# A change to a kernel

A Trainium2 kernel in raw Bass. Each change is traced through the code before it is run; then its result is given, and at the end why.

## The inputs

From the reference program:

~~~python
kernel_name = 'mk_seq_preln_d2_jaxref_r8_31c526'
~~~

The reference program's inputs, by name, type and shape:

~~~text
L0_attn_x: float32 [2, 1024, 128]
L0_attn_Wq: float32 [128, 128]
L0_attn_bq: float32 [128]
L0_attn_Wk: float32 [128, 128]
L0_attn_bk: float32 [128]
L0_attn_Wv: float32 [128, 128]
L0_attn_bv: float32 [128]
L0_attn_Wo: float32 [128, 128]
L0_attn_bo: float32 [128]
L0_ffn_w_gate: float32 [352, 128]
L0_ffn_w_up: float32 [352, 128]
L0_ffn_w_down: float32 [128, 352]
L1_attn_log_A: float32 [128, 32]
L1_attn_B_w: float32 [32, 128]
L1_attn_B_b: float32 [32]
L1_attn_C_w: float32 [32, 128]
L1_attn_C_b: float32 [32]
L1_attn_D_skip: float32 [128]
L1_attn_dt_w: float32 [128, 128]
L1_attn_dt_b: float32 [128]
L1_ffn_gate_w: float32 [128, 8]
L1_ffn_w1: float32 [8, 128, 512]
L1_ffn_b1: float32 [8, 512]
L1_ffn_w2: float32 [8, 512, 128]
L1_ffn_b2: float32 [8, 128]
~~~

## The kernel

This version passes the check below. Parts that the changes do not touch are left out, as marked.

~~~python
from contextlib import ExitStack
import numpy as np
import concourse.bass as bass
from concourse import mybir
F32 = mybir.dt.float32
BF16 = mybir.dt.bfloat16
F32R = mybir.dt.float32r
I32 = mybir.dt.int32
ALU = mybir.AluOpType
ACT = mybir.ActivationFunctionType
AX = mybir.AxisListType
P = 128
BATCH = 2
SEQ = 1024
TOKENS = BATCH * SEQ
D = 128
TILES = TOKENS // P
BANK = 512
CHUNKS = TOKENS // BANK
EPS = 1e-5
HEADS = 16
HD = D // HEADS
QUAD = 4
PASSES = BATCH * HEADS // QUAD
QC = QUAD * HD
KT = SEQ // P
PARTS = 3
PROD = PARTS * PARTS * HD
ROWS = 96
ATT_SCALE = 1.0 / float(np.sqrt(np.float32(HD)))
VW = 16
STEPS = 2 * KT
MAX_TILES = 2
SETS = 3
# ... lines 35 to 38 left out
FFN = 352
# ... lines 40 to 42 left out
NSTATE = 32
EXPERTS = 8
# ... lines 45 to 49 left out
def build_kernel(nc, i, out):
    ctx = ExitStack()
    def sb(name, shape, dt=F32):
        return ctx.enter_context(nc.sbuf_tensor(name, shape, dt))
    def sem(name):
        return ctx.enter_context(nc.semaphore(name))
    with ctx:
        ps = ctx.enter_context(nc.psum_tensor("ps", [P, 8, BANK], F32))
        x = sb("x", [P, TILES, D])
        xc = sb("xc", [P, TILES, D])
        sq = sb("sq", [P, TILES, D])
# ... lines 61 to 74 left out
        sel_b = sb("sel_b", [P, NSTATE], BF16)
        wgate = sb("wgate", [P, EXPERTS])
        b1r = sb("b1r", [EXPERTS * HT, P])
        b2 = sb("b2", [EXPERTS, D])
        tri = sb("tri", [P, EXPERTS, EXPERTS])
        ssm_t = sb("ssm_t", [P, 3, D])
        b1t = sb("b1t", [P, (EXPERTS + 2) * HT])
        b1_now = sb("b1_now", [P, 2, HT])
        phase = ExitStack()
        def sb(name, shape, dt=F32):
            return phase.enter_context(nc.sbuf_tensor(name, shape, dt))
        w4 = sb("w4", [P, 4, D])
        perm = sb("perm", [P, 2, P])
        cos = sb("cos", [P, SEQ])
        sin = sb("sin", [P, SEQ])
        rot = sb("rot", [P, 2, 3, BANK])
        rest = sb("rest", [P, 2, BANK])
        parts = sb("parts", [P, CHUNKS, PARTS, BANK], BF16)
# ... lines 93 to 98 stand in the diff
        wt = sb("wt", [P, 6, D])
        bqk = sb("bqk", [P, 2])
        bperm = sb("bperm", [P, 2, 2])
# ... lines 102 to 112 stand in the diff
        fe = sb("fe", [P, 2, QMAX])
        fblk = sb("fblk", [P, 2, 3, QMAX // QB])
        hid = sb("hid", [P, 2, QMAX])
        hid_q = sb("hid_q", [P, 2, QMAX])
        hid_t = sb("hid_t", [P, 3, BANK])
        gu = sb("gu", [P, 2, 2, QMAX])
        phase.close()
        dbx = sb("dbx", [P, RING, SEQ])
        hst = sb("hst", [P, RING, SEQ])
        cbr = sb("cbr", [P, RING, SEQ])
        hc = sb("hc", [P, RING, SEQ])
        ln_u = sb("ln_u", [P, SEQ])
        a_neg = sb("a_neg", [P, NSTATE])
        dt = sb("dt", [P, TOKENS])
        dtx = sb("dtx", [P, TOKENS])
        zt = sb("zt", [P, TOKENS])
        bc32 = sb("bc32", [P, 2, TOKENS])
        bcp = sb("bcp", [P, TOKENS], BF16)
# ... lines 131 to 136 left out
        act_t = sb("act_t", [P, 2, HT, BANK])
        act_h = sb("act_h", [P, 2, HT, BANK], F32R)
        act_l = sb("act_l", [P, 2, HT, BANK], F32R)
        gate = sb("gate", [P, 2, TOKENS])
        term = sb("term", [P, BANK])
# ... lines 142 to 151 left out
        q_dram = nc.dram_tensor("q_dram", (PASSES, 2, PARTS, QC, BANK), BF16, kind="Internal").ap()
        k_dram = nc.dram_tensor("k_dram", (PASSES, 2, PARTS, QC, BANK), BF16, kind="Internal").ap()
        o_dram = nc.dram_tensor("o_dram", (PASSES, P, SEQ), F32, kind="Internal").ap()
        c_dram = nc.dram_tensor("c_dram", (EXPERTS, TOKENS), F32, kind="Internal").ap()
        s_dram = nc.dram_tensor("s_dram", (BATCH, NSTATE, SEQ), F32, kind="Internal").ap()
        r_dram = nc.dram_tensor("r_dram", (BATCH, HEADS, SEQ), F32, kind="Internal").ap()
# ... lines 158 to 162 left out
        s_rstd = sem("s_rstd")
        s_normed = sem("s_normed")
        s_turned = sem("s_turned")
        s_xt = sem("s_xt")
        s_v1 = sem("s_v1")
        s_p1 = sem("s_p1")
        s_wt_ps = sem("s_wt_ps")
        s_wt = sem("s_wt")
        s_proj = sem("s_proj")
        s_rope_read = sem("s_rope_read")
        s_rope = sem("s_rope")
        s_part1 = sem("s_part1")
        s_rest = sem("s_rest")
        s_part2 = sem("s_part2")
        s_part3 = sem("s_part3")
        s_parts_out = [sem(f"s_parts_out{n}") for n in range(CHUNKS)]
        s_v_ps = sem("s_v_ps")
        s_v = sem("s_v")
# ... lines 181 to 186 stand in the diff
        s_nrow = [sem(f"s_nrow{n}") for n in range(2)]
        s_st = sem("s_st")
        s_exp = sem("s_exp")
        s_pv = sem("s_pv")
        s_o = sem("s_o")
        s_o_out = [sem(f"s_o_out{n}") for n in range(2)]
        s_vq = sem("s_vq")
        s_od = [sem(f"s_od{n}") for n in range(2)]
        s_num = sem("s_num")
        s_rden = sem("s_rden")
        s_ready = sem("s_ready")
        s_att = sem("s_att")
        s_y = sem("s_y")
        s_res = sem("s_res")
        s_out = sem("s_out")
        s_wf = sem("s_wf")
        s_wfz = sem("s_wfz")
        s_quant = sem("s_quant")
# ... lines 205 to 232 left out
        s_c_out = [sem(f"s_c_out{n}") for n in range(BATCH)]
# ... lines 234 to 252 left out
        s_mstep = sem("s_mstep")
# ... lines 254 to 274 left out
        def bc(ap2, n):
            return ap2.unsqueeze(2).to_broadcast([ap2.shape[0], ap2.shape[1], n])
        def abar(slot):
            return ps[:, 2 + 2 * (slot % 2):4 + 2 * (slot % 2), :].rearrange("p k t -> p (k t)")
        def norm_dve_a(k, h):
            a, b = h * TILES // 2, (h + 1) * TILES // 2
            dve_step(nc.vector.tensor_reduce(stat[:, 0, a:b], x[:, a:b, :], AX.X, ALU.add))
# ... lines 282 to 286 left out
        def norm_dve_var(k, h):
            a, b = h * TILES // 2, (h + 1) * TILES // 2
            nc.vector.wait_ge(s_squared, 2 * k + h + 1)
            nc.vector.tensor_reduce(stat[:, 2, a:b], sq[:, a:b, :], AX.X, ALU.add).then_inc(s_var, 1)
# ... lines 291 to 300 left out
        def norm_act(k, h):
# ... lines 302 to 308 left out
            nc.scalar.activation(sq[:, a:b, :], xc[:, a:b, :], ACT.Square).then_inc(s_squared, 1)
# ... lines 310 to 317 left out
        def turn_pe(k, g, bank=None):
# ... lines 319 to 322 left out
            for j in range(4):
                mm = nc.tensor.transpose(ps[:, bank, j * P:(j + 1) * P], xc[:, 4 * g + j, :], ident[:])
            mm.then_inc(s_turned, 1)
        def turn_act(k, g, bank=None):
# ... lines 327 to 330 left out
            if k == 3:
                nc.scalar.wait_ge(s_skip, BATCH)
            nc.scalar.activation(xt[:, g * BANK:(g + 1) * BANK], ps[:, bank, :], ACT.Copy).then_inc(s_xt, 1)
# ... lines 334 to 339 left out
        def quant(n, src, dst, ready, free=None, scaled=None, before_last=None):
# ... lines 341 to 344 left out
            if n >= 2:
                nc.vector.wait_ge(s_quant, n - 1)
            dve_step(nc.vector.tensor_reduce(blk[:, 0], blocks(src), AX.X, ALU.max, apply_absolute_value=True))
            dve_step(nc.vector.tensor_scalar(blk[:, 1], blk[:, 0], 1.0 / 6.0, 1e-12, ALU.mult, ALU.max))
            dve_step(nc.vector.reciprocal(blk[:, 2], blk[:, 1]))
            dve_step(nc.vector.scalar_tensor_tensor(blocks(q), blocks(src), BELOW, bc(blk[:, 2], QB), ALU.mult, ALU.mult))
            if scaled:
                scaled()
            dve_step(nc.vector.tensor_scalar(e.bitcast(I32), q.bitcast(I32), EXP_BITS, HALF_BIT,
                                             ALU.bitwise_and, ALU.bitwise_or))
            dve_step(nc.vector.tensor_scalar(e, e, 1.5, 2.0 ** 22, ALU.max, ALU.mult))
            dve_step(nc.vector.tensor_tensor(q, q, e, ALU.add))
            dve_step(nc.vector.tensor_tensor(q, q, e, ALU.subtract))
            if before_last:
                before_last()
            if free:
                nc.vector.wait_ge(*free)
            nc.vector.tensor_tensor(blocks(dst), blocks(q), bc(blk[:, 1], QB), ALU.mult).then_inc(s_quant, 1)
# ... lines 363 to 368 stand in the diff
            for h in range(2):
                sp.dma_start(x[:, 8 * h:8 * h + 8, :], xv[:, 8 * h:8 * h + 8, :]).then_inc(s_x[h], 16)
            sp.dma_start(ident[:], i["ident"]).then_inc(s_const, 16)
            for n, w in enumerate(("Wq", "Wk", "Wv", "Wo")):
                sp.dma_start(w4[:, n, :], i["L0_attn_" + w]).then_inc(s_const, 16)
            sp.dma_start(perm[:], i["perm"].rearrange("n p c -> p n c")).then_inc(s_const, 16)
            for n, b in enumerate(("bq", "bk")):
                sp.dma_start(bqk[:, n:n + 1], i["L0_attn_" + b].rearrange("(p o) -> p o", o=1)).then_inc(s_const, 16)
            sp.dma_start(cos[:], i["cos"]).then_inc(s_const, 16)
            sp.dma_start(sin[:], i["sin"]).then_inc(s_const, 16)
            for b, t in (("bv", bv_all), ("bo", bo_all)):
                sp.dma_start(t[:], i["L0_attn_" + b].rearrange("(o c) -> o c", o=1).to_broadcast([P, D])).then_inc(s_const, 16)
            sp.wait_ge(s_fill, 1)
            for n in range(SETS):
                for k, t in enumerate((qs[n], ks[n])):
                    sp.dma_start(t[PROD:ROWS].rearrange("n f (a h) t -> n (f a) (h t)", h=2), fill[:, k]).then_inc(s_set, 16)
            sp.wait_ge(s_wfz, 1)
            for n, w in enumerate(("gate", "up")):
# ... lines 387 to 392 left out
            sp.dma_start(wdt[:], i["L1_attn_dt_w"]).then_inc(s_w34, 16)
            sp.dma_start(cols[:, 0:1], col("dt_b")).then_inc(s_w34, 16)
            sp.dma_start(cols[:, 3:4], col("D_skip")).then_inc(s_w34, 16)
            for n in range(4):
                rows = slice(NSTATE * n, NSTATE * (n + 1))
                for m, w in enumerate("BC"):
                    sp.dma_start(wbc[rows, m], i[f"L1_attn_{w}_w"]).then_inc(s_w34, 16)
                    sp.dma_start(cols[rows, 1 + m:2 + m], col(w + "_b")).then_inc(s_w34, 16)
            sp.dma_start(log_a[:], i["L1_attn_log_A"]).then_inc(s_w34, 16)
            sp.dma_start(sel[:], i["sel"]).then_inc(s_w34, 16)
            sp.dma_start(wgate[:], i["L1_ffn_gate_w"]).then_inc(s_w34, 16)
            sp.dma_start(b1r[:], i["L1_ffn_b1"].rearrange("e (h p) -> (e h) p", p=P)).then_inc(s_w34, 16)
            sp.dma_start(b2[:], i["L1_ffn_b2"]).then_inc(s_w34, 16)
            sp.dma_start(tri[:], i["tri"]).then_inc(s_w34, 16)
            def store_parts(u):
                c, kind = divmod(u, 2)
                sp.wait_ge(s_part3, u + 1)
                dst = (q_dram, k_dram)[kind]
# ... lines 411 to 416 stand in the diff
                        "o n (d h) t -> (o n d) (h t)", h=QUAD).unsqueeze(1).to_broadcast([PARTS * HD, PARTS, QUAD * BANK])).then_inc(s_qk[p], 16)
                    for a in range(PARTS):
                        sp.dma_start(ks[p][HD * PARTS * a:HD * PARTS * (a + 1), f], k_dram[bass.ds(it, 1), f].rearrange(
                            "o n (d h) t -> d (o n) (h t)", h=QUAD)).then_inc(s_qk[p], 16)
                sp.dma_start(qs[p][PROD:PROD + 2], fill[0:16, 0, 0:BANK]).then_inc(s_qk[p], 16)
            def store_maxima(it, p, half):
                sp.wait_ge(s_nmax, 2 * it + half + 1)
                for z in range(4):
                    sp.dma_start(
                        qs[p][PROD:PROD + 2, half].rearrange("n h (q t) -> n (h q) t", t=P)[:, :, 32 * z:32 * z + 32],
                        nmax_t[32 * z:32 * z + 32, half, :]).then_inc(s_nrow[half], 16)
            def store_out(it, half):
                sp.wait_ge(s_o, 2 * it + half + 2)
                sp.dma_start(o_dram[bass.ds(it, 1), :, half * BANK:(half + 1) * BANK].rearrange("o r t -> (o r) t"),
                             o_sb[:, half, :]).then_inc(s_o_out[half], 16)
            for u in range(CHUNKS):
                store_parts(u)
            for n in range(CHUNKS):
# ... lines 435 to 440 stand in the diff
            for n in range(CHUNKS):
                sp.wait_ge(s_parts_out[n], 16 * QUAD * 2)
            store_maxima(0, 0, 0)
            store_maxima(0, 0, 1)
            def one_pass(it, p, more, again=None):
                if more:
                    store_maxima(it + 1, (p + 1) % SETS, 0)
# ... lines 448 to 453 stand in the diff
                    store_maxima(it + 1, (p + 1) % SETS, 1)
            def load_out(b):
                sp.wait_ge(s_o_out[0], 16 * (4 * b + 4 + 1))
                sp.wait_ge(s_o_out[1], 16 * (4 * b + 4 + 1))
                rows = o_dram[4 * b:4 * b + 4].rearrange("q (h r) t -> (q h) r t", r=32)
                sp.dma_start(den[:, b], rows[:, HD]).then_inc(s_od[b], 16)
                sp.dma_start(num[:, b * SEQ:(b + 1) * SEQ], rows[:, 0:HD]).then_inc(s_num, 16)
                sp.wait_ge(s_rden, b + 1)
                sp.dma_start(r_dram[b].rearrange("h (c t) -> (h c) t", c=P // HEADS), den[:, b]).then_inc(s_od[b], 16)
                sp.wait_ge(s_od[b], 32)
                sp.dma_start(rden[:, b], r_dram[b].unsqueeze(1).to_broadcast([HEADS, HD, SEQ])).then_inc(s_num, 16)
                sp.wait_ge(s_num, 32 * (b + 1))
                sp.sem_inc(s_ready, 1)
            with sp.Fori(0, PASSES // SETS) as r:
                for p in range(SETS):
                    one_pass(SETS * r + p, p, True, (SETS * r + p + SETS) % PASSES)
            load_out(0)
            one_pass(PASSES - 2, 0, True)
            one_pass(PASSES - 1, 1, False)
            load_out(1)
            def load_expert(e, p):
                sp.dma_start(w12[p][:, 0], i["L1_ffn_w1"][bass.ds(e, 1)].rearrange("o c h -> c (o h)")).then_inc(s_w12[p], 16)
                sp.dma_start(w12[p][:, 1].rearrange("p (t c) -> p t c", c=D),
                             i["L1_ffn_w2"][bass.ds(e, 1)].rearrange("o (t p) c -> p (o t) c", p=P)).then_inc(s_w12[p], 16)
            def load_gate(e, p):
                sp.dma_start(gate[:, p], c_dram[bass.ds(e, 1)].to_broadcast([P, TOKENS])).then_inc(s_gate[p], 16)
# ... lines 480 to 482 left out
            def load_c(b, n, slot):
                m = NSTATE * b + n
                if not (isinstance(m, int) and m < RING):
                    sp.wait_ge(s_hc, m - RING + 1)
                sp.dma_start(cbr[:, slot], s_dram[b, bass.ds(n, 1)].to_broadcast([P, SEQ])).then_inc(s_c[slot], 16)
            for b in range(BATCH):
                sp.wait_ge(s_bc, 4 * (b + 1))
                sp.dma_start(s_dram[b], bc32[0:NSTATE, 1, b * SEQ:(b + 1) * SEQ]).then_inc(s_c_out[b], 16)
# ... lines 491 to 495 left out
            for b in range(BATCH):
# ... lines 497 to 515 left out
        def _(pool):
# ... lines 517 to 523 left out
            for n in range(SETS):
# ... lines 525 to 540 left out
            def values(it, p):
                nc.gpsimd.tensor_copy(vq[p][:, :, :, 0:HD], v[:, bass.ds(it, 1)].rearrange(
                    "p o k (h d) -> p (o k) h d", d=HD)).then_inc(s_vq, 1)
            pool.wait_ge(s_v, 4)
            for p in range(SETS):
                values(p, p)
            with pool.Fori(1, PASSES // SETS) as r:
                for p in range(SETS):
                    pool.wait_ge(s_pv, STEPS * (SETS * (r - 1) + p + 1))
                    values(SETS * r + p, p)
            for p in range(PASSES % SETS):
                pool.wait_ge(s_pv, STEPS * (SETS * (PASSES // SETS - 1) + p + 1))
                values(PASSES - PASSES % SETS + p, p)
# ... lines 554 to 557 left out
            def outflow(b, n, slot, turn):
# ... lines 559 to 561 left out
                if not (isinstance(m, int) and m < RING):
                    pool.wait_ge(s_y3, m - RING + 1)
                nc.gpsimd.tensor_tensor(hc[:, slot], hst[:, slot], cbr[:, slot], ALU.mult).then_inc(s_hc, 1)
            for b in range(BATCH):
# ... lines 566 to 571 left out
            def split_weights(e, p):
                pool.wait_ge(s_w12[p], 16 * (e + 2 - p))
                nc.gpsimd.tensor_tensor(w12_h[:, p], w12[p], zero[:].unsqueeze(2).to_broadcast([P, 2, HIDDEN]),
# ... lines 575 to 577 left out
            pool.wait_ge(s_hc, BATCH * NSTATE)
            pool.wait_ge(s_skip, BATCH)
# ... lines 580 to 589 left out
        def _(act):
# ... lines 591 to 601 left out
            for u in range(2 * CHUNKS):
                b = u % 2
                act.wait_ge(s_rope, u + 1)
                if u >= CHUNKS:
                    act.wait_ge(s_parts_out[u % CHUNKS], 16 * QUAD)
# ... lines 607 to 613 left out
            def one_pass(it, first, between={}):
                for s in range(STEPS):
                    if s in between:
                        between[s]()
                    for j in range(4):
                        n = 4 * s + j
                        if j == 0 and s >= 2:
                            act.wait_ge(s_pv, STEPS * it + s - 1)
                        act.wait_ge(s_st, 4 * STEPS * it + n + 1)
                        nc.scalar.activation(prob[:, n % 8], ps[:, 4 + (first + n) % 3], ACT.Exp,
                                             scale=ATT_SCALE).then_inc(s_exp, 1)
                    if s == KT:
                        evacuate(it, 0)
                evacuate(it, 1)
            def evacuate(it, half):
                act.wait_ge(s_pv, STEPS * it + KT * (half + 1))
                act.wait_ge(s_o_out[half], 16 * (it + 1))
                nc.scalar.activation(o_sb[:, half], ps[:, 7], ACT.Copy).then_inc(s_o, 1)
            for half in range(2):
                act.sem_inc(s_o_out[half], 16)
            with act.Fori(0, PASSES // SETS) as r:
                for p in range(SETS):
                    one_pass(SETS * r + p, 4 * STEPS * p)
            one_pass(PASSES - 2, 0)
# ... lines 638 to 642 left out
            def turned_x(g, bank):
                act.wait_ge(s_turned, 4 + g + 1)
                act.wait_ge(s_v_ps, 4)
                nc.scalar.activation(xt[:, g * BANK:(g + 1) * BANK], ps[:, bank, :], ACT.Copy).then_inc(s_xt, 1)
            def turned_hidden(g):
                for j in range(3):
                    rows = min(P, FFN - j * P)
# ... lines 650 to 652 left out
                    nc.scalar.activation(hid_t[0:rows, j], ps[0:rows, 4 + j], ACT.Copy).then_inc(s_ht, 1)
            def evacuated(p):
                g, m = divmod(p, 2)
                w = slice(m * 2 * FFN, (m + 1) * 2 * FFN)
# ... lines 657 to 664 left out
            one_pass(PASSES - 1, 4 * STEPS, {
# ... lines 666 to 687 left out
            def z_projected(c):
                w = slice(c * BANK, (c + 1) * BANK)
                act.wait_ge(s_zps, 3 * c + 1)
                nc.scalar.activation(zt[:, w], ps[:, 3], ACT.Identity, bias=cols[:, 0:1]).then_inc(s_z, 1)
            def softplus_exp(b):
                w = slice(b * SEQ, (b + 1) * SEQ)
# ... lines 694 to 697 left out
            def first_parts(b):
                w = slice(b * SEQ, (b + 1) * SEQ)
                act.wait_ge(s_bc, 4 * (b + 1))
                nc.scalar.activation(bcp[:, w], bc32[:, 0, w], ACT.Copy).then_inc(s_bp, 1)
            def softplus_ln(b):
                w = slice(b * SEQ, (b + 1) * SEQ)
# ... lines 704 to 707 left out
            def second_parts(b):
                w = slice(b * SEQ, (b + 1) * SEQ)
# ... lines 710 to 723 left out
            def factors(b, n, slot):
                m = NSTATE * b + n
                if not (isinstance(m, int) and m < 2):
                    act.wait_ge(s_scan, m - 1)
                nc.scalar.activation(abar(slot), dt[:, b * SEQ:(b + 1) * SEQ], ACT.Exp,
                                     scale=a_neg[:, bass.ds(n, 1)]).then_inc(s_abar, 1)
# ... lines 730 to 732 left out
            for b in range(BATCH):
# ... lines 734 to 742 left out
            def turn_and_round(g):
                turn_act(3, g)
                nc.scalar.activation(xh[:, g * BANK:(g + 1) * BANK], ps[:, g], ACT.Copy).then_inc(s_xh, 1)
# ... lines 746 to 769 left out
            for n in range(2):
                act.wait_ge(s_combt_ps, n + 1)
                nc.scalar.activation(comb_t[:, n * SEQ:(n + 1) * SEQ].rearrange("e (g t) -> e g t", t=BANK), ps[0:EXPERTS, 4:6],
                                     ACT.Copy).then_inc(s_combt, 1)
            for c in range(CHUNKS):
                act.wait_ge(s_b2, c + 1)
                nc.scalar.activation(acc[:, c * BANK:(c + 1) * BANK], ps[:, 4 + c % 2], ACT.Copy).then_inc(s_acc, 1)
# ... lines 777 to 786 left out
        def _(dve):
# ... lines 788 to 797 left out
            for u in range(2 * CHUNKS):
                c, kind = divmod(u, 2)
                b = u % 2
                t0 = (c % 2) * BANK
                dve.wait_ge(s_proj, u + 1)
                if u >= 2:
                    dve.wait_ge(s_rest, u - 1)
                nc.vector.scalar_tensor_tensor(rot[:, b, 0], ps[:, 4 + 2 * b], bperm[:, 0, kind:kind + 1],
                                               cos[:, t0:t0 + BANK], ALU.add, ALU.mult)
                ins = nc.vector.scalar_tensor_tensor(rot[:, b, 1], ps[:, 5 + 2 * b], bperm[:, 1, kind:kind + 1],
                                                     sin[:, t0:t0 + BANK], ALU.add, ALU.mult)
                ins.then_inc(s_rope_read, 1)
                dve.wait_ge(s_rope_read, u + 1)
                nc.vector.tensor_tensor(rot[:, b, 2], rot[:, b, 0], rot[:, b, 1], ALU.add).then_inc(s_rope, 1)
            for g in range(4):
                b, k0 = divmod(4 * g, KT)
                dve.wait_ge(s_v_ps, g + 1)
                for j in range(4):
                    ins = nc.vector.tensor_tensor(v[:, 4 * b:4 * b + 4, k0 + j, :],
                                                  ps[:, g, j * P:(j + 1) * P].rearrange("p (q c) -> p q c", c=QC),
                                                  bv_all[:].rearrange("p (q c) -> p q c", c=QC), ALU.add)
                ins.then_inc(s_v, 1)
# ... lines 820 to 835 stand in the diff
            with dve.Fori(1, PASSES - 1) as it:
                maxima(it)
            def inverse_denominators(b):
                dve.wait_ge(s_od[b], 16)
                nc.vector.reciprocal(den[:, b], den[:, b]).then_inc(s_rden, 1)
            def attention_out(b):
                w = slice(b * SEQ, (b + 1) * SEQ)
                dve.wait_ge(s_ready, b + 1)
                nc.vector.tensor_tensor(num[:, w], num[:, w], rden[:, b], ALU.mult).then_inc(s_att, 1)
                for g in (2 * b, 2 * b + 1):
                    dve_step(nc.vector.tensor_tensor(x[:, 4 * g:4 * g + 4, :], x[:, 4 * g:4 * g + 4, :],
                                                     bo_all[:].unsqueeze(1).to_broadcast([P, 4, D]), ALU.add))
                    dve.wait_ge(s_y, g + 1)
                    nc.vector.tensor_tensor(x[:, 4 * g:4 * g + 4, :], x[:, 4 * g:4 * g + 4, :],
                                            ps[:, 4 * b + g % 2, :].rearrange("p (t c) -> p t c", c=D), ALU.add).then_inc(s_res, 1)
            inverse_denominators(0)
            maxima(PASSES - 1)
            attention_out(0)
# ... lines 854 to 859 stand in the diff
                for m in range(2):
                    p = 2 * g + m
                    w = slice(m * 2 * FFN, (m + 1) * 2 * FFN)
                    dve.wait_ge(s_silu, 2 * p + 2)
                    nc.vector.tensor_tensor(hid[:, g % 2, w], gu[:, g % 2, 0, w], gu[:, g % 2, 1, w],
                                            ALU.mult).then_inc(s_hid, 1)
                quant(HID_PIECE[g], hid[:, g % 2], hid_q[:, g % 2], (s_hid, 2 * g + 2), **order)
            def down(g):
                dve.wait_ge(s_down, g + 1)
                nc.vector.tensor_tensor(x[:, 4 * g:4 * g + 4, :], x[:, 4 * g:4 * g + 4, :],
                                        ps[:, 7].rearrange("p (t c) -> p t c", c=D), ALU.add).then_inc(s_res, 1)
            hidden(0, scaled=lambda: inverse_denominators(1))
            attention_out(1)
            dve.wait_ge(s_res, 4)
            norm_dve_a(1, 1)
            hidden(1, scaled=lambda: norm_dve_var(1, 1), before_last=lambda: norm_dve_scale(1, 1))
            down(0)
            quant(4, x_half(xc, 1), x_half(sq, 1), (s_normed, 4))
# ... lines 878 to 883 left out
            def bc_projected(c):
                w = slice(c * BANK, (c + 1) * BANK)
# ... lines 886 to 888 left out
            def softplus_u(b):
                w = slice(b * SEQ, (b + 1) * SEQ)
# ... lines 891 to 894 left out
            def softplus_lost(b):
                w = slice(b * SEQ, (b + 1) * SEQ)
                dve.wait_ge(s_u, b + 1)
                dve_step(nc.vector.scalar_tensor_tensor(dt[:, w], dtx[:, w], 1.0, dt[:, w], ALU.subtract, ALU.subtract))
            def softplus_dt(b):
                w = slice(b * SEQ, (b + 1) * SEQ)
# ... lines 901 to 903 left out
            def inflow_factor(b):
                w = slice(b * SEQ, (b + 1) * SEQ)
# ... lines 906 to 924 left out
            def inflow(b, n, slot):
                m = NSTATE * b + n
                dve.wait_ge(s_bb, m + 1)
                if not (isinstance(m, int) and m < RING):
                    dve.wait_ge(s_scan, m - RING + 1)
                nc.vector.tensor_tensor(dbx[:, slot].rearrange("p (k t) -> p k t", k=2),
                                        dtx[:, b * SEQ:(b + 1) * SEQ].rearrange("p (k t) -> p k t", k=2),
                                        ps[:, 0:2], ALU.mult).then_inc(s_dbx, 1)
            def scan(b, n, slot):
# ... lines 934 to 936 left out
                if not (isinstance(m, int) and m < RING):
                    dve.wait_ge(s_hc, m - RING + 1)
                nc.vector.tensor_tensor_scan(hst[:, slot], abar(slot), dbx[:, slot], 0.0, ALU.mult, ALU.add).then_inc(s_scan, 1)
            def skip(b):
                w = slice(b * SEQ, (b + 1) * SEQ)
# ... lines 942 to 953 left out
            for b in range(BATCH):
# ... lines 955 to 961 left out
                dve.wait_ge(s_dt, 2 * BATCH)
# ... lines 963 to 966 left out
                for n in range(NSTATE - RING, NSTATE):
                    if NSTATE * b + n + 1 < BATCH * NSTATE:
# ... lines 969 to 972 left out
            skip(BATCH - 1)
            norm_dve_var(3, 0)
            add_scanned(1)
            def lower_x(c):
                w = slice(c * BANK, (c + 1) * BANK)
# ... lines 978 to 984 left out
            def next_bias(e, p):
                nc.vector.tensor_scalar(b1_now[:, p], b1t[:, bass.ds(HT * e, HT)], 1.0, None, ALU.mult).then_inc(s_b1_now, 1)
# ... lines 987 to 1004 left out
            l_e = lg[:].unsqueeze(3).to_broadcast(shape)
            l_j = lg[:].unsqueeze(2).to_broadcast(shape)
            nc.vector.tensor_tensor(gt[:], l_j, l_e, ALU.is_gt)
            dve_step(nc.vector.tensor_tensor(eq[:], l_j, l_e, ALU.is_equal))
            dve_step(nc.vector.tensor_tensor(eq[:], eq[:], tri[:].unsqueeze(1).to_broadcast(shape), ALU.mult))
            dve_step(nc.vector.tensor_tensor(gt[:], gt[:], eq[:], ALU.add))
            dve_step(nc.vector.tensor_reduce(rank[:], gt[:], AX.X, ALU.add))
            nc.vector.tensor_reduce(top[:, 0], lg[:], AX.X, ALU.max)
# ... lines 1013 to 1015 left out
            dve_step(nc.vector.tensor_reduce(top[:, 1], rank[:], AX.X, ALU.add))
# ... lines 1017 to 1026 left out
            def combine(k, u):
                m = UNITS * k + u
                e, c = divmod(u, CHUNKS)
                w = slice(c * BANK, (c + 1) * BANK)
# ... lines 1031 to 1065 left out
        def _(pe):
# ... lines 1067 to 1071 left out
            for n in range(2):
                mm = nc.tensor.matmul(ps[:, 5, 2 * D + 2 * n:2 * D + 2 * n + 2], perm[:, n], bqk[:], start=True, stop=True)
            mm.then_inc(s_wt_ps, 1)
            turn_pe(0, 0)
            turn_pe(0, 1)
            pe.wait_ge(s_wt, 3)
            for u in range(2 * CHUNKS):
                if u == CHUNKS - 1:
                    turn_pe(0, 2)
                    turn_pe(0, 3)
                c, kind = divmod(u, 2)
                pe.wait_ge(s_xt, c + 1)
                if u >= 2:
                    pe.wait_ge(s_rope_read, u - 1)
                for n in range(2):
                    mm = nc.tensor.matmul(ps[:, 4 + 2 * (u % 2) + n], wt[:, 2 * kind + n, :],
                                          xt[:, c * BANK:(c + 1) * BANK], start=True, stop=True)
                mm.then_inc(s_proj, 1)
            for g in range(4):
                pe.wait_ge(s_xt, 4)
                for j in range(4):
                    t = 4 * g + j
# ... lines 1094 to 1108 stand in the diff
                    half, kt = divmod(s, KT)
# ... lines 1110 to 1125 stand in the diff
            def products(it, p, s):
                half, kt = divmod(s, KT)
                if s == 0:
                    pe.wait_ge(s_vq, it + 1)
                if kt == 0:
                    pe.wait_ge(s_o, 2 * it + half + 1)
                pe.wait_ge(s_exp, 4 * STEPS * it + 4 * s + 4)
                for j in range(QUAD):
# ... lines 1134 to 1148 stand in the diff
                    pe.wait_ge(s_exp, 4 * STEPS * PASSES)
                for g in (2 * b, 2 * b + 1):
                    for j in range(4):
                        t = 4 * g + j
                        mm = nc.tensor.matmul(ps[:, 4 * b + g % 2, j * P:(j + 1) * P], num[:, t * P:(t + 1) * P], wt[:, 5, :],
                                              start=True, stop=True)
                    mm.then_inc(s_y, 1)
            def turn_weights():
                pe.wait_ge(s_quant, 1)
                pe.wait_ge(s_res, 2)
                for n in range(2):
                    for j in range(3):
                        rows = min(P, FFN - j * P)
                        nc.tensor.transpose(ps[:, 1 + n, j * P:j * P + rows], wfq[0:rows, (3 * n + j) * D:(3 * n + j + 1) * D],
                                            ident[0:rows, 0:rows])
                for j in range(3):
                    rows = min(P, FFN - j * P)
                    mm = nc.tensor.transpose(ps[0:rows, 3, j * D:(j + 1) * D], wfq[:, 6 * D + j * P:6 * D + j * P + rows], ident[:])
                mm.then_inc(s_wft_ps, 1)
            def turn_x(g, bank):
                for j in range(4):
                    mm = nc.tensor.transpose(ps[:, bank, j * P:(j + 1) * P], sq[:, 4 * g + j, :], ident[:])
                mm.then_inc(s_turned, 1)
            def gate_up(p):
                if p % 4 == 0:
                    pe.wait_ge(s_xt, 4 + p // 2 + 2)
                for n in range(2):
                    if p:
                        pe.wait_ge(s_silu, 2 * p - 1 + n)
                    for t in range(2):
                        mm = nc.tensor.matmul(ps[:, 2 * n + t, 0:FFN], xt[:, (2 * p + t) * P:(2 * p + t + 1) * P],
                                              wgu_t[:, n, :], start=True, stop=True)
                    mm.then_inc(s_gu, 1)
            def turn_hidden(g):
                pe.wait_ge(s_quant, HID_PIECE[g] + 1)
                for j in range(3):
                    rows = min(P, FFN - j * P)
                    if g:
                        pe.wait_ge(s_ht, 3 * g - 3 + j + 1)
                    for t in range(4):
                        mm = nc.tensor.transpose(ps[0:rows, 4 + j, t * P:(t + 1) * P],
                                                 hid_q[:, g % 2, t * FFN + j * P:t * FFN + j * P + rows], ident[:])
                    mm.then_inc(s_ht_ps, 1)
            def down(g):
                pe.wait_ge(s_ht, 3 * g + 3)
                if g:
                    pe.wait_ge(s_res, 4 + g)
                else:
                    pe.wait_ge(s_o, 2 * PASSES + 1)
                for t in range(4):
                    for j in range(3):
                        rows = min(P, FFN - j * P)
                        mm = nc.tensor.matmul(ps[:, 7, t * D:(t + 1) * D], hid_t[0:rows, j, t * P:(t + 1) * P],
                                              wd_t[0:rows, j, :], start=(j == 0), stop=(j == 2))
                mm.then_inc(s_down, 1)
            def turn_first_x():
                pe.wait_ge(s_quant, 2)
# ... lines 1206 to 1212 stand in the diff
            project_out(1)
            pe.wait_ge(s_res, 4)
            turn_hidden(0)
            down(0)
            turn_hidden(1)
            down(1)
            pe.wait_ge(s_quant, X_PIECE[1] + 1)
            turn_x(2, 4)
            turn_x(3, 5)
            for p in range(4, PAIRS):
                gate_up(p)
            pe.wait_ge(s_w34, 16 * N_W34)
            pe.wait_ge(s_silu, 2 * PAIRS)
            nc.tensor.transpose(ps[:, 0, 0:D], wdt[:], ident[:])
            for n in range(2):
                nc.tensor.transpose(ps[:, 0, (n + 1) * D:(n + 2) * D], wbc[:, n], ident[:])
            nc.tensor.transpose(ps[:, 0, 3 * D:3 * D + EXPERTS * HT], b1r[:],
# ... lines 1230 to 1236 left out
            def project(c):
                pe.wait_ge(s_xt, 8 + max(c, 1) + 1)
                for n in range(3):
# ... lines 1240 to 1244 left out
                    nc.tensor.matmul(ps[:, 3 - n], ssm_t[:, n], xt[:, c * BANK:(c + 1) * BANK],
# ... lines 1246 to 1254 left out
            def rows(b, n):
                m = NSTATE * b + n
                pick = sel_b[:, bass.ds(n, 1)].to_broadcast([P, P])
                if not (isinstance(m, int) and m < 1):
                    pe.wait_ge(s_dbx, m)
                for k in range(2):
                    mm = nc.tensor.matmul(ps[:, k], pick, bcp[:, b * SEQ + k * BANK:b * SEQ + (k + 1) * BANK],
                                          start=True, stop=True)
                mm.then_inc(s_bb, 1)
            def total(b, n, slot):
                m = NSTATE * b + n
                first = isinstance(n, int) and n == 0
                last = isinstance(n, int) and n == NSTATE - 1
                pe.wait_ge(s_hc, m + 1)
                if first and b:
                    pe.wait_ge(s_skip, b)
                for k in range(2):
                    mm = nc.tensor.matmul(ps[:, 6 + k], ident[:], hc[:, slot, k * BANK:(k + 1) * BANK], start=first, stop=last)
                mm.then_inc(s_y3, 1)
# ... lines 1274 to 1277 left out
            def turn_y(b):
                pe.wait_ge(s_skip, b + 1)
                for g in (2 * b, 2 * b + 1):
                    for j in range(4):
                        t = 4 * g + j
                        mm = nc.tensor.transpose(ps[:, g, j * P:(j + 1) * P], zt[:, t * P:(t + 1) * P], ident[:])
                    mm.then_inc(s_yt, 1)
            LAG = RING - 1
            for b in range(BATCH):
                pe.wait_ge(s_bp3, b + 1)
                for n in range(RING):
                    rows(b, n)
# ... lines 1290 to 1292 left out
                with pe.Fori(1, NSTATE // RING) as k:
                    for n in range(RING):
                        rows(b, RING * k + n)
                        total(b, RING * k + n - LAG, (n + 1) % RING)
            pe.wait_ge(s_dbx, BATCH * NSTATE)
            turn_y(0)
            for n in range(LAG):
                total(BATCH - 1, NSTATE - LAG + n, (n + 1) % RING)
# ... lines 1301 to 1308 left out
            def first_product(k, u):
                m = UNITS * k + u
                e, c = divmod(u, CHUNKS)
                w = slice(c * BANK, (c + 1) * BANK)
                if c == 0:
                    pe.wait_ge(s_w_l, 2 * k + e + 1)
                for h in range(HT):
                    pe.wait_ge(s_gelu, HT * m + h + 1)
                    cols = slice(h * P, (h + 1) * P)
                    split_product(ps[:, h], w12_h[:, e, 0, cols], w12_l[:, e, 0, cols], xh[:, w], xl[:, w],
                                  True, True).then_inc(s_l1, 1)
            def second_product(k, u):
# ... lines 1321 to 1323 left out
                for h in range(HT):
                    if h % 2 == 0:
                        pe.wait_ge(s_act_l, 2 * m + h // 2 + 1)
                    cols = slice(h * D, (h + 1) * D)
                    mm = split_product(ps[:, 6 + u % 2], w12_h[:, e, 1, cols], w12_l[:, e, 1, cols],
                                       act_h[:, u % 2, h], act_l[:, u % 2, h], h == 0, h == HT - 1)
                mm.then_inc(s_l2, 1)
            def turn_back(c):
# ... lines 1332 to 1334 left out
                for j in range(4):
                    mm = nc.tensor.transpose(ps[:, 4 + c % 2, j * P:(j + 1) * P], acc[:, c * BANK + j * P:c * BANK + (j + 1) * P], ident[:])
                mm.then_inc(s_back, 1)
# ... lines 1338 to 1340 left out
            pe.wait_ge(s_scan, BATCH * NSTATE)
            for t in range(TILES):
                pe.wait_ge(s_xt, 12 + t // 4 + 1)
                mm = nc.tensor.matmul(ps[:, 4, t * EXPERTS:(t + 1) * EXPERTS], xt[:, t * P:(t + 1) * P], wgate[:],
                                      start=True, stop=True)
            mm.then_inc(s_lgps, 1)
# ... lines 1347 to 1352 left out
            for n in range(2):
                if n:
                    pe.wait_ge(s_combt, n)
                for t in range(8 * n, 8 * n + 8):
                    mm = nc.tensor.transpose(ps[0:EXPERTS, 4 + t // 4 % 2, (t % 4) * P:(t % 4 + 1) * P], comb[:, t, :], ident[:])
                mm.then_inc(s_combt_ps, 1)
            pe.wait_ge(s_combt, 2)
            for c in range(CHUNKS):
                if c >= 2:
                    pe.wait_ge(s_acc, c - 1)
                nc.tensor.matmul(ps[:, 4 + c % 2], b2[:], comb_t[:, c * BANK:(c + 1) * BANK], start=True, stop=True).then_inc(s_b2, 1)
# ... lines 1364 to 1384 left out
def constants():
    f32 = np.float32
    inv = f32(1.0) / np.power(f32(10000.0), np.arange(0, HD, 2, dtype=f32) / f32(HD)).astype(f32)
    ang = (np.arange(SEQ, dtype=f32)[:, None] * inv[None, :]).astype(f32).astype(np.float64)
    ang = np.concatenate([ang, ang], axis=-1).T
    sign = np.where(np.arange(HD) % 2 == 0, -1.0, 1.0)[:, None]
    order = np.arange(P).reshape(HEADS // QUAD, QUAD, HD).transpose(0, 2, 1).ravel()
# ... lines 1392 to 1406 left out
def kernel(**inputs):
# ... lines 1408 to 1415 left out
    out = nc.dram_tensor("out_x", (BATCH, SEQ, D), F32, kind="ExternalOutput").ap()
# ... lines 1417 to 1419 left out
~~~

## The check

Each version is built for the chip and then run in the instruction-level simulator with its race detector on. The run must end, and the outputs must be finite and agree with the reference within bounds. A version can fail by a data race, a semaphore race, a deadlock, NaN or inf, wrong values, a read of memory that it has not written, or a refusal by the build. The simulator fills memory that was never written with NaN and refuses most reads of bytes that still belong to an earlier tile.

## Change 1, to the kernel above

~~~diff
--- before.py
+++ after.py
@@ -93,6 +93,7 @@
         fill = sb("fill", [4 * (ROWS - PROD), 2, 2 * BANK], BF16)
         stacks = [[sb(f"{w}{n}", [ROWS, 2, QUAD, BANK], BF16) for w in ("qs", "ks")] for n in reversed(range(SETS))][::-1]
         qs, ks = ([pair[n] for pair in stacks] for n in range(2))
+        qm, km = ([sb(f"{w}{n}", [P, 2, BANK], BF16) for n in range(SETS)] for w in ("qm", "km"))
         prob = sb("prob", [P, 8, BANK])
         vq = [sb(f"vq{n}", [P, KT, QUAD, VW]) for n in range(SETS)]
         v = sb("v", [P, PASSES, KT, QC])
@@ -102,11 +103,12 @@
         bv_all = sb("bv_all", [P, D])
         bo_all = sb("bo_all", [P, D])
         nmax = sb("nmax", [P, 2, 16])
+        nmax_k = sb("nmax_k", [P, 2, 2, QUAD, 4])
         nmax_p = sb("nmax_p", [P, 32], BF16)
         nmax_t = sb("nmax_t", [P, 2, 32], BF16)
         o_sb = sb("o_sb", [P, 2, BANK])
         den = sb("den", [P, BATCH, HEADS * SEQ // P])
-        rden = sb("rden", [P, BATCH, SEQ])
+        rden = sq[:].rearrange("p (b t) c -> p b (t c)", b=BATCH)
         num = sb("num", [P, TOKENS])
         phase.close()
         fx = sb("fx", [P, 2, QMAX])
@@ -181,6 +183,7 @@
         s_fill = sem("s_fill")
         s_set = sem("s_set")
         s_qk = [sem(f"s_qk{n}") for n in range(SETS)]
+        s_qm = [sem(f"s_qm{n}") for n in range(SETS)]
         s_score = sem("s_score")
         s_max = sem("s_max")
         s_nmax = sem("s_nmax")
@@ -363,6 +366,7 @@
         N_CONST = 6 + 4 + 2
         N_W34 = 3 + 16 + 6
         LOADS = 16 * (2 * (PARTS + 1) + 1)
+        HEAD_LOADS = 16 * 2 * 3 * QUAD
         @block.sync
         def _(sp):
             xv = i["L0_attn_x"].rearrange("b (t p) c -> p (b t) c", p=P)
@@ -411,6 +415,15 @@
                 for g in range(QUAD):
                     sp.dma_start(dst[4 * (c // 2) + g, c % 2].rearrange("n c t -> c n t"),
                                  parts[QC * g:QC * g + QC, u % CHUNKS]).then_inc(s_parts_out[u % CHUNKS], 16)
+            def load_heads(it, p):
+                for f in range(2):
+                    for h in range(QUAD):
+                        q, k = (t[bass.ds(it, 1), f].rearrange("o n (d h) t -> (o n d) h t", h=QUAD)[0:2 * HD, h]
+                                for t in (q_dram, k_dram))
+                        sp.dma_start(km[p][32 * h:32 * h + 32, f], k.unsqueeze(0).to_broadcast([2, 2 * HD, BANK])).then_inc(s_qm[p], 16)
+                        for a in range(2):
+                            sp.dma_start(qm[p][32 * h + 16 * a:32 * h + 16 * a + 16, f],
+                                         q[HD * a:HD * a + HD].unsqueeze(0).to_broadcast([2, HD, BANK])).then_inc(s_qm[p], 16)
             def load(it, p):
                 for f in range(2):
                     sp.dma_start(qs[p][0:PROD, f], q_dram[bass.ds(it, 1), f].rearrange(
@@ -435,6 +448,7 @@
                 sp.wait_ge(s_parts_out[n], 16 * QUAD)
             sp.wait_ge(s_set, 16 * 2 * SETS)
             for p in range(SETS):
+                load_heads(p, p)
                 load(p, p)
             for u in range(CHUNKS, 2 * CHUNKS):
                 store_parts(u)
@@ -448,6 +462,7 @@
                 store_out(it, 0)
                 if again is not None:
                     sp.wait_ge(s_pv, STEPS * (it + 1))
+                    load_heads(again, p)
                     load(again, p)
                 store_out(it, 1)
                 if more:
@@ -820,16 +835,20 @@
             def maxima(it):
                 for half in range(2):
                     for n in range(16):
-                        t = 16 * half + n
-                        dve.wait_ge(s_score, 32 * it + t + 1)
-                        nc.vector.tensor_reduce(nmax[:, half, n:n + 1], ps[:, 2 * (t % 2):2 * (t % 2) + 2, :],
-                                                AX.XY, ALU.max, negate=True).then_inc(s_max, 1)
-                    w = 2 * (2 * it + half)
+                        u = 16 * half + n
+                        qt, kk, pair = n // 4, n % 4 // 2, n % 2
+                        dve.wait_ge(s_score, 32 * it + u + 1)
+                        nc.vector.tensor_reduce(nmax_k[:, half, kk, 2 * pair:2 * pair + 2, qt], ps[:, 2 * pair:2 * pair + 2, :],
+                                                AX.X, ALU.max, negate=True).then_inc(s_max, 1)
+                    w = 3 * (2 * it + half)
                     dve.wait_ge(s_max, 32 * it + 16 * half + 16)
+                    nc.vector.tensor_tensor(nmax[:, half], nmax_k[:, half, 0].rearrange("p h q -> p (h q)"),
+                                            nmax_k[:, half, 1].rearrange("p h q -> p (h q)"), ALU.min).then_inc(s_mstep, 1)
+                    dve.wait_ge(s_mstep, w + 1)
                     nc.vector.tensor_copy(nmax_p[:, 0:16], nmax[:, half]).then_inc(s_mstep, 1)
-                    dve.wait_ge(s_mstep, w + 1)
+                    dve.wait_ge(s_mstep, w + 2)
                     nc.vector.tensor_tensor(nmax_p[:, 16:32], nmax[:, half], nmax_p[:, 0:16], ALU.subtract).then_inc(s_mstep, 1)
-                    dve.wait_ge(s_mstep, w + 2)
+                    dve.wait_ge(s_mstep, w + 3)
                     dve.wait_ge(s_nrow[half], 64 * it)
                     nc.vector.transpose(nmax_t[:, half, :], nmax_p[:]).then_inc(s_nmax, 1)
             maxima(0)
@@ -854,6 +873,7 @@
             dve.wait_ge(s_res, 2)
             norm_dve_a(1, 0)
             dve.wait_ge(s_qk[SETS - 1], LOADS * (PASSES // SETS + 1))
+            dve.wait_ge(s_qm[SETS - 1], HEAD_LOADS * (PASSES // SETS + 1))
             quant(0, wf[:], wfq[:], (s_wf, 16 * 5), scaled=lambda: norm_dve_var(1, 0), before_last=lambda: norm_dve_scale(1, 0))
             quant(1, x_half(xc, 0), x_half(sq, 0), (s_normed, 3))
             def hidden(g, **order):
@@ -1094,15 +1114,17 @@
                     mm = nc.tensor.matmul(ps[:, g, j * P:(j + 1) * P], xt[:, t * P:(t + 1) * P], wt[:, 4, :],
                                           start=True, stop=True)
                 mm.then_inc(s_v_ps, 1)
-            def score_half(it, p, t, kk):
-                half, h, q = t // 16, t % 16 // 4, t % 4
-                if kk == 0 and not (isinstance(it, int) and it == 0 and t < 2):
-                    pe.wait_ge(s_max, 32 * it + t - 1)
-                mm = nc.tensor.matmul(ps[:, 2 * (t % 2) + kk], qs[p][:, half, h, q * P:(q + 1) * P],
-                                      ks[p][:, kk, h, :], start=True, stop=True)
-                if kk == 1:
-                    mm.then_inc(s_score, 1)
-            def one_pass(it, p, first, more, loads=None, between={}):
+            def score_pair(it, p, u):
+                half, qt, kk, pair = u // 16, u % 16 // 4, u % 4 // 2, u % 2
+                if not (isinstance(it, int) and it == 0 and u < 2):
+                    pe.wait_ge(s_max, 32 * it + u - 1)
+                for n in range(2):
+                    rows = slice(32 * (2 * pair + n), 32 * (2 * pair + n + 1))
+                    mm = nc.tensor.matmul(ps[:, 2 * pair + n], qm[p][rows, half, qt * P:(qt + 1) * P],
+                                          km[p][rows, kk, :], start=True, stop=True)
+                mm.then_inc(s_score, 1)
+            def one_pass(it, p, first, loads, more, between={}):
+                pe.wait_ge(s_qk[p], LOADS * loads)
                 for s in range(STEPS):
                     if s in between:
                         between[s]()
@@ -1110,16 +1132,15 @@
                     if kt == 0:
                         pe.wait_ge(s_nrow[half], 64 * (it + 1))
                     if more and s == 0:
-                        pe.wait_ge(s_qk[(p + 1) % SETS], LOADS * loads)
-                    todo = [(MAX_TILES * s + n // 2, n % 2) for n in range(2 * MAX_TILES)] if more else []
+                        pe.wait_ge(s_qm[(p + 1) % SETS], HEAD_LOADS * (loads + (p + 1) // SETS))
                     for j in range(QUAD):
                         n = 4 * s + j
                         if n >= 3:
                             pe.wait_ge(s_exp, 4 * STEPS * it + n - 2)
                         nc.tensor.matmul(ps[:, 4 + (first + n) % 3], ks[p][:, kt // 4, j, kt % 4 * P:(kt % 4 + 1) * P],
                                          qs[p][:, half, j, :], start=True, stop=True).then_inc(s_st, 1)
-                        for t, kk in todo[len(todo) * j // 4:len(todo) * (j + 1) // 4]:
-                            score_half(it + 1, (p + 1) % SETS, t, kk)
+                        if more and j % 2:
+                            score_pair(it + 1, (p + 1) % SETS, MAX_TILES * s + j // 2)
                         if s >= 1 and j == (QUAD - 1 if more else QUAD - 2):
                             products(it, p, s - 1)
                 products(it, p, STEPS - 1)
@@ -1134,15 +1155,14 @@
                     mm = nc.tensor.matmul(ps[32 * j:32 * j + VW, 7], vq[p][:, kt, j, :], prob[:, (4 * s + j) % 8],
                                           start=(kt == 0), stop=(kt == KT - 1))
                 mm.then_inc(s_pv, 1)
-            pe.wait_ge(s_qk[0], LOADS)
+            pe.wait_ge(s_qm[0], HEAD_LOADS)
             pe.wait_ge(s_v, 4)
-            for t in range(32):
-                score_half(0, 0, t, 0)
-                score_half(0, 0, t, 1)
+            for u in range(32):
+                score_pair(0, 0, u)
             with pe.Fori(0, PASSES // SETS) as r:
                 for p in range(SETS):
-                    one_pass(SETS * r + p, p, 4 * STEPS * p, True, r + 1 + (p + 1) // SETS)
-            one_pass(PASSES - 2, 0, 0, True, PASSES // SETS + 1)
+                    one_pass(SETS * r + p, p, 4 * STEPS * p, r + 1, True)
+            one_pass(PASSES - 2, 0, 0, PASSES // SETS + 1, True)
             def project_out(b):
                 pe.wait_ge(s_att, b + 1)
                 if b:
@@ -1206,7 +1226,7 @@
                 turn_x(0, 0)
                 pe.wait_ge(s_wft, 3)
                 turn_x(1, 1)
-            one_pass(PASSES - 1, 1, 4 * STEPS, False, between={1: lambda: project_out(0), 8: turn_weights, 12: turn_first_x})
+            one_pass(PASSES - 1, 1, 4 * STEPS, PASSES // SETS + 1, False, between={1: lambda: project_out(0), 8: turn_weights, 12: turn_first_x})
             pe.wait_ge(s_wft, 3)
             for p in range(4):
                 gate_up(p)
~~~

### Trace

1. The hunks, in order.
 - qm and km: three slots each, [128, 2, 512] bf16, placed after the stacks. nmax_k [128, 2, 2, 4, 4] is new. rden becomes a view of sq.
 - s_qm[0..2] and HEAD_LOADS = 16·2·3·4 = 384 are new.
 - load_heads: 24 DMAs per call from q_dram/k_dram into qm/km, issued before each load on SP.
 - maxima: units are now (half, qt, kk, pair). Each reduces two banks separately, and an extra min step is added; s_mstep goes from 2 to 3 per half.
 - DVE gains a wait on s_qm[2] before the reused space is written.
 - score_half becomes score_pair (K = 32 row tiles, banks 0..3). one_pass waits s_qk of its own slot at its start and s_qm of the next slot before scoring.
 - The prologue waits s_qm[0] in place of s_qk[0]. The call sites pass new load counts.

2. Contents of qm/km. The source view is `"o n (d h) t -> (o n d) h t"` cut to 16 rows, so row 8n+d is part n, dimension d, n = 0, 1. km rows 32h+16c+8n+d repeat it for c = 0, 1. qm rows 32h+16a+8b+d take q part a, broadcast over b. Row 16a+8b+d therefore pairs q part a with k part b at the same d: all four products. Each DMA has equal counts on both sides: 2·16·512 = 32·512 and 2·8·512 = 16·512. The destinations step partitions in dim 0 only. Contents are right.

3. Row tiles. Matmul n uses rows 32·(2·pair+n), starts 0/32/64/96, and bank 2·pair+n. The Trainium skill's PSUM page warns about different row tiles in one bank at the same time. Here head h always goes to bank h, and the K = 96 and K = 128 matmuls of the pass go to banks 4 to 7. s_score is on the second matmul of the pair; the skill's TensorE page says matmuls complete in program order, so one increment on the last is enough. Closed.

4. Score banks against DVE. At unit u PE waits `32 * it + u - 1`: u = 2 waits 1, meaning unit 0 of the same pair has been reduced; u = 31 waits 30, unit 29 reduced. At it = 1, u = 0 waits 31, unit 30 of the previous pass, which used pair 0. One pass issues MAX_TILES·s + j//2 for j = 1, 3, s = 0..15: units 0..31, each once. Closed.

5. maxima values. u = 16·half + 4·qt + 2·kk + pair. Input is [128, 2, 512], output [128, 2] at heads 2·pair and 2·pair+1, column qt. Negated maxima of the two key halves are joined by `ALU.min`, the right operator. Flattening "h q" gives 4h+q, the former order. The wait for s_max at 32·it+16·half+16 covers all reductions. s_mstep: first half of pass 0 waits 1, 2, 3; pass 7, half 1 has w = 45 and waits 46, 47, 48; total 48 = 3·16. Using two of the three parts shifts the softmax reference slightly, but the same nmax enters numerator and denominator. Closed.

6. Load counts. PASSES = 8, SETS = 3. Slot 0 holds passes 0, 3, 6; slot 1 holds 1, 4, 7; slot 2 holds 2, 5 and the dummy 0. PE at it = 3r+p waits s_qk[p] ≥ 144·(r+1). For scores, p = 0, 1 wait 384·(r+1) on slots 1, 2, and p = 2 waits 384·(r+2) on slot 0. Pass 6 waits 3·144, then 3·384 on slot 1. Pass 7 waits 3·144. Every target is reachable: load_heads for it+3 is issued after s_pv ≥ 16·(it+1), needing nothing later. No cycle.

7. Overwriting qm/km. Slot p is refilled after pass `it` finishes its products; the scores reading it were issued during pass it-1. Closed by `sp.wait_ge(s_pv, STEPS * (it + 1))`.

8. rden on sq. rden[:, b] is tiles 8b..8b+7. load_out(b) writes it after s_rden; DVE multiplies after s_ready. norm 1 on half b follows norm_dve_a(1, b), which follows attention_out(b). While half 1 is loaded, quant(1) and turn_x(0/1) use half 0 only. The first printed norm's use of sq is finished long before s_rden. Some of norm_act is left out; nothing printed conflicts.

9. What did the removed waits also protect? Formerly the prologue's `pe.wait_ge(s_qk[0], LOADS)` and the in-pass wait on s_qk[(p+1) % SETS] stood ahead of the scores, hence ahead of s_score, s_max, s_nmax and store_maxima. load ends with
`sp.dma_start(qs[p][PROD:PROD+2], fill[0:16, 0, 0:BANK]).then_inc(s_qk[p], 16)`,
which writes rows 72 and 73 of qs[p] (16·512 = 2·2·4·512 elements). store_maxima writes `qs[p][PROD:PROD+2, half]`, the same rows. Is the fill still complete before the maxima land?

10. Slot 0, pass 0. SP issues load_heads(0,0) (s_qm[0]) and then load(0,0) (s_qk[0]). PE waits s_qm[0] ≥ 384 and s_v ≥ 4 and scores units 0..31. DVE raises s_nmax to 1. SP passes `sp.wait_ge(s_nmax, 1)` and writes rows 72/73. The wait on s_qk[0] ≥ 144 comes only at one_pass(0) on PE, after the scores, and the s_nmax chain does not pass through it. SP's own waits between are s_part3, s_parts_out and s_nmax; none is s_qk.

11. Slot 1, pass 1: scores wait s_qm[1] ≥ 384 within one_pass(0); PE waits s_qk[1] only at one_pass(1). store_maxima(1, 1, 0) therefore has no ordering after the fill write of load(1,1). At a middle trip, pass 3 in slot 0: scores during pass 2 wait s_qm[0] ≥ 768, while the fill counted in s_qk[0] = 288 is unobserved. The same gap appears each time.

12. Does queue order on SP close it? The skill's DMA page says that two DMAs through the same engine or queue are not ordered, and that the completion semaphore is the ordering available. s_qm was raised by DMAs issued before the fill, so even the strongly ordered semaphore write covers nothing issued later. The later s_parts_out increments may sit behind the fill on some SDMA engines for passes 0 to 2, but they are not the fill's completion semaphore. If the fill landed last, it would erase the maxima rows. The suspicion stands.

13. Remaining places. The two new arrays add 12 KiB, rden gives back 8 KiB, and nmax_k adds 256 bytes; the total cannot be formed. The reused space is guarded for the dummy load by the two DVE waits on s_qk[2] and s_qm[2].

14. Weighing. The arithmetic, counts and banks hold. The one fault is two DMA writes to rows 72/73 of qs[p], fill and maxima, left unordered once scoring stopped waiting on s_qk; it exists on every schedule and is first met at store_maxima(0, 0, 0). Timing probably keeps the values right, so a race report is the expected failure. What remains for a pass is a detector that takes DMAs of one queue as ordered.

Verdict before the run: it fails with a data race (chance of passing: 18 in 100).

### Result

The version passed the check. It also gave the right result on a Trainium2 chip.

## Why change 1 passed

A near version failed with a semaphore race:

~~~text
SemaphoreRace: The program ends on core 0 but no engine of the core is ordered after these semaphore increments. Wait for each on core 0 before the program ends (a plain Pool drain also waits for Pool's own DMAs):
  semaphore $134 s_qm2: SP (I-567) (incremented it to 784), SP (I-568) (incremented it to 800), SP (I-573) (incremented it to 816), 20 more, and last SP (I-650) (incremented it to 1152)
~~~

From that version to this one:

~~~diff
--- before.py
+++ after.py
@@ -874,4 +874,5 @@
             norm_dve_a(1, 0)
             dve.wait_ge(s_qk[SETS - 1], LOADS * (PASSES // SETS + 1))
+            dve.wait_ge(s_qm[SETS - 1], HEAD_LOADS * (PASSES // SETS + 1))
             quant(0, wf[:], wfq[:], (s_wf, 16 * 5), scaled=lambda: norm_dve_var(1, 0), before_last=lambda: norm_dve_scale(1, 0))
             quant(1, x_half(xc, 0), x_half(sq, 0), (s_normed, 3))
~~~

The easiest place to break was the fill of rows 72 and 73 of `qs[p]`, since scoring now waits on `s_qm`. Two printed chains still put it before `store_maxima`.

- **Passes 0 to 2:** `sp.wait_ge(s_parts_out[n], 16 * QUAD * 2)` needs stores issued after the fills.
- **Pass 3:** its fill is issued before `store_out(0, 1)`. `evacuate(1, 1)` waits `s_o_out[1]` at 32, and `products` of pass 2 waits `s_o` at 5. Both precede the scores of pass 3 from unit 4 on, and the `s_nmax` of 7 needs units 0 to 15. Passes 4 to 7 repeat this pattern.

By the Trainium skill's DMA page, a semaphore increment lands after every earlier write from its SDMA engine. By its count rule, these stores use 16 engines (32 and 128 partitions) and the fill 2. That the checker reasons this way is likely, not shown.

The near version shows what the added DVE wait prevents. The last slot 2 load has `again` = (3 + 2 + 3) % 8 = 0. Its 24 `load_heads` DMAs raise `s_qm2` from 768 to 1152, and no scores consume them. The message lists 784 up to 1152. `dve.wait_ge(s_qm[SETS - 1], HEAD_LOADS * (PASSES // SETS + 1))` waits for exactly 384·3 = 1152.

The trace in hindsight. Step 12 went wrong, and the conclusions of steps 11 and 14 rest on it. Step 10 is true as far as it goes: no printed wait on `s_qk` stands before `store_maxima(0, 0, 0)`. It set the later increments aside because "they are not the fill's completion semaphore". It assumed that only the fill's own semaphore can order it, although the same skill page says a strongly ordered increment follows all earlier writes of its engine. Counting engines would have shown the stores behind the fill cover both of its engines.

Step 11's "The same gap appears each time" was not traced past `s_qk`. The waits on `s_o_out`, `s_o` and `s_nrow` in `evacuate`, `products` and `maxima` were printed, and in `maxima` the `s_nrow[half]` wait of `64 * it` also needs writes issued after the fill. Step 14 called the fault present "on every schedule", which is false.

Step 13 saw the DVE wait only as a guard of reused space and missed its role at the program's end. The space and load counts recount correctly.

To carry over. When a DMA loses the direct wait on its semaphore, follow the later waited DMAs from the same issuer and compare the engines each uses before calling its write unordered. For a new semaphore, check that the last, unused prefetch is also waited for before the program ends.
